# A change to a kernel

A Trainium2 kernel in Tile for eight cores. Each change is traced through the code before it is run; then its result is given, and at the end why.

## The inputs

From the reference program:

~~~python
kernel_name = 'mk_recurrent_d1_jaxref_r8_79795c'
~~~

The reference program's inputs, by name, type and shape, before any split over the cores:

~~~text
L0_attn_X: bfloat16 [8, 512, 128]
L0_attn_W_KQV: bfloat16 [384, 128]
L0_attn_W_O: bfloat16 [128, 128]
L0_ffn_norm_scale: bfloat16 [128]
L0_ffn_gate_w: bfloat16 [128, 8]
L0_ffn_gate_b: bfloat16 [8]
L0_ffn_mlp1_w: bfloat16 [8, 128, 512]
L0_ffn_mlp1_b: bfloat16 [8, 512]
L0_ffn_mlp2_w: bfloat16 [8, 256, 128]
L0_ffn_mlp2_b: bfloat16 [8, 128]
~~~

## The kernel

This version passes the check below.

~~~python
from contextlib import ExitStack
import numpy as np
import ml_dtypes
import concourse.bass as bass
from concourse import libnrt, mybir
BF = mybir.dt.bfloat16
F32 = mybir.dt.float32
ACT = mybir.ActivationFunctionType
ALU = mybir.AluOpType
ENG = mybir.EngineType
NH, DH, S, D, E = 16, 8, 512, 128, 8
ALPHA, LIMIT, EPS = 1.702, 7.0, 1e-5
WB_PARTS = ((0, 2), (2, 8))
SAFE_SCORE = 60.0
SILU_CAP = ALPHA * LIMIT / (1.0 + float(np.exp(-ALPHA * LIMIT)))
ORDER = (
    "lg:P lm00:P xt:P rA:D gm1:P lm11:P la11:D la00:A lm10:P gm0:P xe:A si1:A la10:D kp1:P kx1:D th:A rB:L vm:P "
    "si0:A kp2:P kx2:D gm4:P lm01:P qp2:P mm1:D si4:A la01:D gm3:P qx2:D kad:L si3:A gk:L qp1:P qx1:D qad:L "
    "qm2:L wtr:P gm2:P lm71:P lm20:P wtc:D si2:A gm5:P la71:D si5:A la20:D lm61:P la61:D gm7:P qm3:L gq:D lm21:P "
    "lm60:P km2:L la21:D gm6:P lm50:P la60:D lm40:P si7:A S511:P ga:L la50:D gmm:P qm0:L la40:D gr:D km1:L "
    "lm70:P gt:P mn3:D la70:D si6:A gf:D vc:D tl:A M511:P X511:A qm1:L S311:P km3:L M311:P bp:L X311:A lm31:P "
    "la31:D if mn2:D S611:P V511:P km0:L mn7:D X611:A wm2:D mm2:D mn0:D M611:L S510:P lm41:P lm30:P S711:P pr2:D "
    "V311:P V611:P X510:A X711:A S411:P V510:P S010:P X411:A M711:L se2:P wm0:D M411:L S310:P mm0:D pr0:D V711:P "
    "wm3:L la41:D X010:A S410:P se0:P mm6:D X310:A S011:P V411:P xa:P mn5:D X410:A mn6:D X011:A S211:P X211:A "
    "lm51:P S710:P V410:P mm4:D mn4:D S110:P V010:P wm6:D M011:L pr6:D mm7:D V310:P sb:P X710:A S111:P wm5:L "
    "mn1:D la30:D se6:P mm3:D X110:A S201:P la51:D V011:P wm7:D X111:A S001:P M211:L V211:P mm5:D wm1:L V110:P "
    "V710:P pr5:L X201:A S210:P M111:D V111:P X001:A S610:P pr7:D se7:P M001:L X210:A S101:P X610:A pr1:D se1:P "
    "S401:P V210:P X101:A S701:P X401:A wm4:D pr4:D se4:P S601:P X701:A V610:P S301:P pr3:D se3:P X601:A S501:P "
    "se5:P on1:D tp1:P V001:P M401:L X301:A M301:D tc1:D M701:L V701:P M201:L X501:A M601:L V401:P sp1:P ta1:A "
    "g21:D V301:P og1:D M101:L V101:P V201:P ta0:A M501:L V501:P V601:P on0:D tp0:P g20:D tc0:D sp0:P og0:D"
)
def input_shard_spec():
    return {"L0_attn_X": (("core_a", "core_b", "hbm"), None, None)}
def _tables():
    bf = ml_dtypes.bfloat16
    p = np.arange(128)
    inv = 1.0 / 10000.0 ** (2.0 * ((p % DH) // 2) / DH)
    ang = inv[:, None] * np.arange(S)[None, :]
    sgn = np.where(p % 2 == 0, -1.0, 1.0)[:, None]
    rot = np.concatenate([np.cos(ang), sgn * np.sin(ang)], axis=1).astype(bf)
    qpos = (2 * np.arange(64)[None, :] + np.arange(2)[:, None]).reshape(1, 128)
    causal = np.where(qpos < p[:, None], -1e30, 0.0)
    per_head = p[:, None] // DH == np.arange(NH)[None, :]
    idm = np.concatenate([np.eye(128), np.eye(128)[p ^ 1], causal, per_head, causal == 0.0], axis=1).astype(bf)
    iota = np.tile(np.arange(8, dtype=np.float32), (128, 1))
    hm = ((p[:, None] // DH) % 4 == np.arange(4)[None, :]).astype(np.float32)
    return rot, idm, np.concatenate([iota, hm], axis=1).astype(np.float32)
def bview(t, offset, dims):
    a = t[:] if not isinstance(t, bass.AP) else t
    return bass.AP(a.tensor, a.offset + offset, [list(a.ap[0])] + [list(d) for d in dims])
def kernel(tc, ins, outs):
    nc = tc.nc
    X = ins["L0_attn_X"]
    out = outs[0]
    rot_np, idm_np, io_np = _tables()
    rot_d = nc.inline_tensor(rot_np, name="tab_rot")
    idm_d = nc.inline_tensor(idm_np, name="tab_idm")
    io_d = nc.inline_tensor(io_np, name="tab_io")
    wt_d = nc.dram_tensor("wt_scratch", [8, S], BF)
    with (
        tc.sbuf_pool(name="sb", bufs=1) as sb,
        tc.sbuf_pool(name="wk", bufs=3) as wk,
        tc.psum_pool(name="ps", bufs=2) as ps,
        ExitStack() as late,
        tc.manual_schedule(engines={ENG.PE, ENG.Activation, ENG.DVE, ENG.Pool}),
    ):
        x = sb.tile([128, 4, D], BF, name="x")
        nc.sync.dma_start(out=x[:].rearrange("p (h j) d -> p h (j d)", h=2),
                          in_=X[0].rearrange("(h p j) d -> p h (j d)", h=2, j=2))
        idt = sb.tile([128, 384 + NH + 128], BF, name="idt")
        nc.scalar.dma_start(out=idt[:], in_=idm_d[:, :])
        ident = idt[:, 0:128]
        nsc = sb.tile([128, 1], BF, name="nsc")
        nc.gpsimd.dma_start(out=nsc[:], in_=ins["L0_ffn_norm_scale"][:].unsqueeze(1))
        gw = sb.tile([128, E], BF, name="gw")
        nc.gpsimd.dma_start(out=gw[:], in_=ins["L0_ffn_gate_w"][:, :])
        b1 = sb.tile([128, E, 4], BF, name="b1")
        nc.gpsimd.dma_start(out=b1[:], in_=ins["L0_ffn_mlp1_b"][:, :].rearrange("e (p k) -> p e k", k=4))
        gb = sb.tile([128, E], BF, name="gb")
        nc.gpsimd.dma_start(out=gb[:], in_=ins["L0_ffn_gate_b"][:].partition_broadcast(128))
        b2r = sb.tile([8, D], BF, name="b2r")
        nc.gpsimd.dma_start(out=b2r[:], in_=ins["L0_ffn_mlp2_b"][:, :])
        w1 = sb.tile([128, E, 512], BF, name="w1")
        def load_w1(e0, e1):
            nc.sync.dma_start(out=w1[:, e0:e1, :], in_=ins["L0_ffn_mlp1_w"][e0:e1].rearrange("e d f -> d e f"))
        wkqv = sb.tile([128, 3, D], BF, name="wkqv")
        nc.sync.dma_start(out=wkqv[:], in_=ins["L0_attn_W_KQV"][:, :].rearrange("(c e) d -> e c d", e=128))
        io = sb.tile([128, 12], F32, name="io")
        nc.sync.dma_start(out=io[:], in_=io_d[:, :])
        load_w1(0, 2)
        wo = sb.tile([128, D], BF, name="wo")
        nc.sync.dma_start(out=wo[:], in_=ins["L0_attn_W_O"][:, :])
        rot = sb.tile([128, 2 * S], BF, name="rot")
        nc.sync.dma_start(out=rot[:], in_=rot_d[:, :])
        C, Sn = rot[:, 0:S], rot[:, S:2 * S]
        load_w1(2, 5)
        load_w1(5, 8)
        w2 = sb.tile([128, E, 2, D], BF, name="w2")
        nc.sync.dma_start(out=w2[:], in_=ins["L0_ffn_mlp2_w"][:, :, :].rearrange("e (p c) d -> p e c d", c=2))
        warm = sb.tile([128, 1], F32, name="warm")
        nc.vector.memset(warm[:], 1.0)
        nc.scalar.activation(warm[:], warm[:], ACT.Sqrt)
        dummy = sb.tile([128, S], BF, name="dummy")
        nc.vector.memset(dummy[:], 0.0)
        every = sb.tile([128, 2, 8, 2 * D], BF, name="every")
        nc.vector.memset(every[:, 1, 1:8, :], 0.0)
        nc.scalar.copy(every[:, 0, 1:8, :], bview(dummy, 0, [[0, 7], [1, 256]]))
        wpad = sb.tile([128, 4, 128], BF, name="wpad")
        nc.gpsimd.memset(wpad[:], 0.0)
        fb = sb.tile([128, 4, D], BF, name="fb")
        qm = sb.tile([128, 4, S], BF, name="qm")
        for g in range(3):
            nc.vector.memset(qm[:, g, :], 0.0)
        NPZ = 8
        pzs = [sb.tile([128, 4, 256], BF, name=f"pz{i}") for i in range(NPZ)]
        b2p = sb.tile([128, D], BF, name="b2p")
        st = sb.tile([128, 4, 6], F32, name="st")
        mv = sb.tile([128, 4, 2], F32, name="mv")
        for t in range(4):
            nc.vector.bn_stats(st[:, t, :], x[:, t, :])
        for t in range(4):
            nc.vector.bn_aggr(mv[:, t, :], st[:, t, :])
        mean, var = mv[:, :, 0], mv[:, :, 1]
        ve = sb.tile([128, 2, 4], F32, name="ve")
        s8 = sb.tile([128, 2, 4], F32, name="s8")
        r8 = sb.tile([128, 2, 4], F32, name="r8")
        nm1 = sb.tile([128, 4], F32, name="nm1")
        nc.vector.tensor_scalar(ve[:, 0, :], var, EPS, None, ALU.add)
        nc.vector.tensor_scalar(ve[:, 1, :], var, 1.0 + EPS, EPS * EPS, ALU.mult, ALU.add)
        nc.scalar.activation(s8[:], ve[:], ACT.Sqrt)
        nc.vector.memset(qm[:, 3, :], 0.0)
        nc.scalar.activation(warm[:], warm[:], ACT.Silu)
        ns32 = sb.tile([128, 1], F32, name="ns32")
        nc.scalar.copy(ns32[:], nsc[:])
        nc.vector.reciprocal(r8[:], s8[:])
        r1 = r8[:, 0, :]
        xn = sb.tile([128, 4, D], BF, name="xn")
        zt = sb.tile([128, 4, D], BF, name="zt")
        for t in range(4):
            nc.vector.tensor_scalar(zt[:, t, :], x[:, t, :], mv[:, t, 0:1], r8[:, 1, t:t + 1], ALU.subtract, ALU.mult)
        nc.vector.scalar_tensor_tensor(nm1[:], mean, -1.0, r1, ALU.mult, ALU.mult)
        vx = sb.tile([128, 4, NH, DH + 1], BF, name="vx")
        nc.gpsimd.memset(vx[:], 2.0)
        for pz in pzs[:4]:
            nc.gpsimd.memset(pz[:, :, 0:64], 0.0)
        def xn_dve(t):
            nc.vector.tensor_scalar(xn[:, t, :], x[:, t, :], mv[:, t, 0:1], r1[:, t:t + 1], ALU.subtract, ALU.mult)
        xn_dve(0)
        for t in (2, 3):
            nc.gpsimd.tensor_scalar(xn[:, t, :], x[:, t, :], r1[:, t:t + 1], nm1[:, t:t + 1], ALU.mult, ALU.add)
        b1g = sb.tile([128, E, 2], F32, name="b1g")
        b1l = sb.tile([128, E, 2], F32, name="b1l")
        b1v = b1[:].rearrange("p e (c two) -> p e c two", two=2)
        nc.scalar.mul(b1g[:], b1v[:, :, :, 0], ALPHA)
        tT = sb.tile([128, S], BF, name="tT")
        xnT = sb.tile([128, S], BF, name="xnT")
        wT = sb.tile([128, 6, 128], BF, name="wT")
        wTp = sb.tile([128, S], BF, name="wTp")
        wB = sb.tile([128, E, S], BF, name="wB")
        sl = sb.tile([128, E, 2, S], BF, name="sl")
        kr = sb.tile([128, S], BF, name="kr")
        qr = sb.tile([128, S], BF, name="qr")
        kmh = sb.tile([128, 4, S], BF, name="kmh")
        def w1s(e, c, lin):
            return bview(w1, e * 512 + 2 * c + lin, [[4, 128]])
        gts = {}
        def glu_mm(e):
            g = gts[e] = ps.tile([128, 2, S], F32, tag="s", name="g")
            for c in range(2):
                nc.tensor.matmul(g[:, c, :], lhsT=w1s(e, c, 0), rhs=tT[:], start=True, stop=True)
        def silu(e):
            for c in range(2):
                nc.scalar.activation(sl[:, e, c, :], gts[e][:, c, :], ACT.Silu, scale=ALPHA, bias=b1g[:, e, c:c + 1])
        def silu_gate(e):
            glu_mm(e)
            silu(e)
        pl = late.enter_context(tc.psum_pool(name="pl", bufs=2, reuse_waits="tile"))
        early = late.enter_context(ExitStack())
        px = early.enter_context(tc.psum_pool(name="px", bufs=2))
        def mtile(shape, dt=F32):
            return px.tile(shape, dt, tag="x", name="x_p")
        def ltile(shape, dt=F32):
            return pl.tile(shape, dt, tag="l", name="l")
        pt = mtile([128, S])
        for _ in range(9):
            nc.tensor.matmul(pt[:], lhsT=dummy[:, 0:128], rhs=dummy[:], start=True, stop=True)
        pa = mtile([128, 4, 128])
        for c in range(2):
            nc.tensor.matmul(pa[:, 2 * c:2 * c + 2, :], lhsT=wkqv[:, c, :], rhs=idt[:, 0:256], start=True, stop=True)
        pb_ = ltile([128, 2, 128], BF)
        nc.tensor.transpose(pb_[:, 0, :], wkqv[:, 2, :], ident)
        nc.tensor.transpose(pb_[:, 1, :], wo[:], ident)
        nc.gpsimd.tensor_scalar(b1l[:], b1v[:, :, :, 1], 1.0, None, ALU.add)
        nc.scalar.copy(wT[:, 0:4, :], pa[:])
        nc.scalar.copy(wT[:, 4:6, :], pb_[:])
        for pz in pzs[4:]:
            nc.gpsimd.memset(pz[:, :, 0:64], 0.0)
        nc.gpsimd.memset(b2p[:], 0.0)
        nc.gpsimd.memset(fb[:], 0.0)
        pt = ltile([128, S], BF)
        for t in range(4):
            nc.tensor.transpose(pt[:, t * 128:(t + 1) * 128], zt[:, t, :], ident)
        nc.vector.tensor_scalar(tT[:], pt[:], ns32[:], None, ALU.mult)
        xn_dve(1)
        mine = sb.tile([128, 4, D], BF, name="mine")
        att = sb.tile([128, 4, D], BF, name="att")
        gate = sb.tile([128, 4, D], F32, name="gate")
        tz = sb.tile([128, 4, D], F32, name="tz")
        rsc = float(DH) ** -0.5
        lcs, scs, acts, pbs, sps, ops = {}, {}, {}, {}, {}, {}
        bank = {}
        eng_of = {"P": nc.tensor, "A": nc.scalar, "D": nc.vector, "L": nc.gpsimd}
        def copy(eng, dst, src):
            (eng.copy if eng is nc.scalar else eng.tensor_copy)(dst, src)
        lg = sb.tile([128, 4, E], F32, name="lg")
        mx = sb.tile([128, 4, 8], F32, name="mx")
        mi = sb.tile([128, 4, 8], mybir.dt.uint32, name="mi")
        dv = sb.tile([128, 4], F32, name="dv")
        pk = sb.tile([128, 2, 4], F32, name="pk")
        th_t = sb.tile([128, 4], F32, name="th")
        eqs = [sb.tile([128, 4, 8], F32, name=f"eq{k}") for k in range(2)]
        def lg_mm(eng):
            p = bank["lg"] = mtile([128, 4, E])
            for t in range(4):
                nc.tensor.matmul(p[:, t, :], lhsT=tT[:, t * 128:(t + 1) * 128], rhs=gw[:], start=True, stop=True)
        def rA(eng):
            nc.vector.tensor_tensor(lg[:], bank["lg"][:], gb[:].unsqueeze(1).to_broadcast([128, 4, E]), ALU.add)
            for t in range(4):
                nc.vector.max(mx[:, t, :], lg[:, t, :])
            for t in range(4):
                nc.vector.max_index(mi[:, t, :], mx[:, t, :], lg[:, t, :])
            nc.vector.tensor_tensor(dv[:], mx[:, :, 0], mx[:, :, 1], ALU.subtract)
            iob = io[:, 0:8].unsqueeze(1).to_broadcast([128, 4, 8])
            for k in range(2):
                nc.vector.tensor_tensor(eqs[k][:], iob, mi[:, :, k:k + 1].to_broadcast([128, 4, 8]), ALU.is_equal)
        def th(eng):
            nc.scalar.activation(th_t[:], dv[:], ACT.Tanh, scale=0.5)
        def rB(eng):
            for k in range(2):
                eng.tensor_scalar(pk[:, k, :], th_t[:], (0.5 - k) / ALPHA, 0.5 / ALPHA, ALU.mult, ALU.add)
            for k in range(2):
                eng.tensor_tensor(eqs[k][:], eqs[k][:], pk[:, k, :].unsqueeze(2).to_broadcast([128, 4, 8]), ALU.mult)
            eng.tensor_tensor(wpad[:, :, 0:8], eqs[0][:], eqs[1][:], ALU.add)
        def wtr(eng):
            p = bank["wt"] = mtile([128, S], BF)
            for t in range(4):
                nc.tensor.transpose(p[:, t * 128:(t + 1) * 128], wpad[:, t, :], ident)
        def wtc(eng):
            copy(eng, wTp[:], bank["wt"][:])
            nc.sync.dma_start(out=wt_d[:, :], in_=wTp[0:8, :])
            for lo, hi in WB_PARTS:
                nc.sync.dma_start(out=wB[:, lo:hi, :], in_=wt_d[lo:hi, :].partition_broadcast(128))
        def xt(eng):
            p = bank["xt"] = mtile([128, S])
            for t in range(4):
                nc.tensor.matmul(bview(p, (t // 2) * 256 + t % 2, [[2, 128]]), lhsT=xn[:, t, :], rhs=ident,
                                 start=True, stop=True, skip_group_check=True)
        def xe(eng):
            copy(eng, xnT[:], bank["xt"][:])
        rots = {}
        def rot_p(eng, n, i):
            p = bank[n, i] = ltile([128, S])
            nc.tensor.matmul(p[:], lhsT=wT[:, 2 * (n == "q") + i - 1, :], rhs=xnT[:], start=True, stop=True)
        def rot_x(eng, n, i):
            r = rots[n, i] = wk.tile([128, S], BF, name=f"rp{i}")
            nc.vector.tensor_tensor(r[:], bank[n, i][:], (C, Sn)[i - 1], ALU.mult)
        def rot_add(eng, n):
            eng.tensor_tensor((kr if n == "k" else qr)[:], rots[n, 1][:], rots[n, 2][:], ALU.add)
        def kmask(eng, j):
            mask = io[:, 8 + j:9 + j]
            if eng is nc.scalar:
                nc.scalar.mul(kmh[:, j, :], kr[:], mask)
            else:
                eng.tensor_scalar(kmh[:, j, :], kr[:], mask, 1.0, ALU.mult, ALU.mult)
        def qspread(eng, g):
            copy(eng, qm[32 * g:32 * g + 32, g, :], qr[32 * g:32 * g + 32, :])
        def vm(eng):
            p = bank["v"] = mtile([128, 4, D])
            for t in range(4):
                nc.tensor.matmul(p[:, t, :], lhsT=xnT[:, t * 128:(t + 1) * 128], rhs=wT[:, 4, :], start=True, stop=True)
        def vc(eng):
            copy(eng, vx[:, :, :, 0:DH], bank["v"][:].rearrange("p t (h d) -> p t h d", d=DH))
        py = []
        def ypool():
            if not py:
                early.close()
                py.append(late.enter_context(tc.psum_pool(name="py", bufs=1, reuse_waits="tile")))
            return py[0]
        def lm(eng, e, c):
            p = bank["l", e, c] = ltile([128, S])
            nc.tensor.matmul(p[:], lhsT=w1s(e, c, 1), rhs=tT[:], start=True, stop=True)
        def la(eng, e, c):
            if e not in lcs:
                lcs[e] = wk.tile([128, 2, S], BF, name="lc", bufs=8)
            lc, p = lcs[e], bank["l", e, c]
            if eng is nc.scalar:
                nc.scalar.activation(lc[:, c, :], p[:], ACT.Identity, bias=b1l[:, e, c:c + 1])
            else:
                nc.vector.tensor_tensor(lc[:, c, :], p[:], b1l[:, e, c:c + 1].to_broadcast([128, S]), ALU.add)
        def mn(eng, e):
            sc = scs[e] = wk.tile([128, 2, S], BF, name="sc", bufs=8)
            nc.vector.tensor_scalar(sc[:], sl[:, e], SILU_CAP, None, ALU.min)
        def mm_(eng, e):
            nc.vector.tensor_scalar(lcs[e][:], lcs[e][:], LIMIT + 1.0, 1.0 - LIMIT, ALU.min, ALU.max)
        def wm(eng, e):
            eng.tensor_tensor(scs[e][:], scs[e][:], wB[:, e, :].unsqueeze(1).to_broadcast([128, 2, S]), ALU.mult)
        def product(eng, e):
            act = acts[e] = wk.tile([128, 2, S], BF, name="act", bufs=8)
            eng.tensor_tensor(act[:], lcs[e][:], scs[e][:], ALU.mult)
        def second(eng, e):
            first = "y" not in bank
            if first:
                bank["y"] = ypool().tile([128, 4, D], F32, tag="y", name="y_p")
            y_p, act = bank["y"], acts[e]
            for t in range(4):
                for c in range(2):
                    nc.tensor.matmul(y_p[:, t, :], lhsT=act[:, c, t * 128:(t + 1) * 128], rhs=w2[:, e, c, :],
                                     start=first and t == 0 and c == 0, stop=False, skip_group_check=True)
        def bias_rows(eng):
            nc.gpsimd.tensor_scalar(b2p[0:8, :], b2r[:], ALPHA, 1.0, ALU.mult, ALU.mult)
        def second_bias(eng):
            for t in range(4):
                nc.tensor.matmul(bank["y"][:, t, :], lhsT=wTp[:, t * 128:(t + 1) * 128], rhs=b2p[:], start=False,
                                 stop=False, skip_group_check=True)
        def halves(half):
            return slice(2 * half, 2 * half + 2)
        def y_add(eng):
            for t in range(4):
                nc.tensor.matmul(bank["y"][:, t, :], lhsT=ident, rhs=xn[:, t, :], start=False, stop=False,
                                 skip_group_check=True)
        def z_tanh(eng, half):
            r = halves(half)
            nc.scalar.activation(tz[:, r, :], bank["y"][:, r, :], ACT.Tanh, scale=0.5)
        def z_gate(eng, half):
            r = halves(half)
            nc.vector.scalar_tensor_tensor(gate[:, r, :], tz[:, r, :], 1.0, bank["y"][:, r, :], ALU.add, ALU.mult)
        def heads(u):
            j, g = u // 2, 2 * (u % 2)
            return (4 * g + j, 4 * g + 4 + j)
        npz = [0]
        def scores(eng, u, half, diag):
            sp = sps[u, half, diag] = ps.tile([128, 2, S], F32, tag="s", name="sp")
            def mm(hh, h, kb, p0, n, off, jst, start):
                nc.tensor.matmul(bview(sp, hh * S + off, [[jst, 2], [1, n]]),
                                 lhsT=kmh[:, h % 4, kb * 128:(kb + 1) * 128],
                                 rhs=bview(qm, (h // 4) * S + 256 * half + 2 * p0, [[1, 2], [2, n]]),
                                 start=start, stop=True, skip_group_check=True)
            for hh, h in enumerate(heads(u)):
                if diag:
                    mm(hh, h, 2 * half, 0, 128, 128, 256, True)
                    mm(hh, h, 2 * half + 1, 64, 64, 64, 256, False)
                else:
                    mm(hh, h, 0, 0, 128, 0, 128, True)
                    mm(hh, h, 1, 0, 128, 256, 128, False)
        def exps(eng, u, half, diag):
            sp = sps[u, half, diag]
            if diag:
                pb = pzs[npz[0] % NPZ]
                npz[0] += 1
                nc.scalar.activation(pb[:, :, 64:256], bview(sp, 64, [[256, 4], [1, 192]]), ACT.Exp, scale=rsc)
            else:
                pb = wk.tile([128, 2, S], BF, name="pb", bufs=8)
                nc.scalar.activation(pb[:], sp[:], ACT.Exp, scale=rsc)
            pbs[u, half, diag] = pb
        def causal(eng, u, half, diag):
            if eng is nc.tensor:
                for hh in range(2):
                    nc.tensor.matmul(bview(sps[u, half, diag], hh * S + 64, [[64, 2], [256, 2], [1, 64]]), lhsT=ident,
                                     rhs=bview(idt, 256, [[0, 2], [64, 2], [1, 64]]),
                                     start=False, stop=True, skip_group_check=True)
            elif eng is nc.vector:
                v = bview(pbs[u, half, diag], 64, [[512, 2], [256, 2], [64, 2], [1, 64]])
                nc.vector.tensor_tensor(v, v, bview(idt, 384 + NH, [[0, 2], [64, 2], [0, 2], [1, 64]]), ALU.mult)
            else:
                v = bview(pbs[u, half, diag], 64, [[512, 2], [256, 2], [64, 2], [1, 64]])
                nc.gpsimd.affine_select(out=v, in_=v, pattern=[[0, 2], [1, 2], [0, 2], [2, 64]], base=0,
                                        channel_multiplier=-1, compare_op=ALU.is_ge, fill=0.0)
        def values(eng, u, half, diag):
            first = half not in ops
            if first:
                ops[half] = ypool().tile([128, 2, NH, DH + 1], F32, tag="o", name="o_p")
            o_p, pb = ops[half], pbs[u, half, diag]
            for hh, h in enumerate(heads(u)):
                for j in range(2):
                    if diag:
                        blocks = [(2 * half, 256 * j + 128), (2 * half + 1, 256 * j)]
                    else:
                        blocks = [(0, 128 * j), (1, 256 + 128 * j)]
                    for kb, off in blocks:
                        nc.tensor.matmul(o_p[:, j, h, :], lhsT=bview(pb, hh * S + off, [[1, 128]]),
                                         rhs=vx[:, kb, h, :], start=first, stop=False, skip_group_check=True)
                        first = False
        flag = sb.tile([128, 1], mybir.dt.int32, name="flag")
        sq = {}
        def square(eng, n):
            t, src = sb.tile([128, S], BF, name="sq" + n), kr if n == "k" else qr
            if eng is nc.scalar:
                nc.scalar.activation(t[:], src[:], ACT.Square)
            else:
                eng.tensor_tensor(t[:], src[:], src[:], ALU.mult)
            sq[n] = t
        def square_sum(eng):
            sq["s"] = sb.tile([128, S], BF, name="sqs")
            eng.tensor_tensor(sq["s"][:], sq["k"][:], sq["q"][:], ALU.add)
        over = sb.tile([128, 1], BF, name="over")
        def norms(eng):
            p = bank["n"] = ltile([128, 4, NH])
            for t in range(4):
                nc.tensor.matmul(p[:, t, :], lhsT=sq["s"][:, t * 128:(t + 1) * 128], rhs=idt[:, 384:384 + NH],
                                 start=True, stop=True)
        def norm_max(eng):
            nmax = sb.tile([128, 1], F32, name="nmax")
            nc.vector.tensor_reduce(nmax[:], bank["n"][:], axis=mybir.AxisListType.XY, op=ALU.max)
            nc.vector.tensor_scalar(over[:], nmax[:], SAFE_SCORE * float(DH) ** 0.5, None, ALU.is_gt)
        def bound(eng):
            p = bank["b"] = ltile([128, 1])
            nc.tensor.matmul(p[:], lhsT=over[:].to_broadcast([128, 128]), rhs=idt[:, 384 + NH + 127:384 + NH + 128], start=True, stop=True)
        def set_flag(eng):
            nc.vector.tensor_scalar(flag[:], bank["b"][:], 0.0, None, ALU.is_gt)
        def exact_softmax():
            v = nc.values_load(flag[0:1, 0:1], engines=[ENG.PE, ENG.Activation, ENG.DVE, ENG.Pool, ENG.SP],
                               min_val=0, max_val=1)
            qv = qm[:].rearrange("p g (h q j) -> p g h j q", h=2, j=2)
            with tc.If(v != 0):
                with tc.For_i(0, 4, 1) as g:
                    with tc.For_i(0, 4, 1) as j:
                        for t in range(4):
                            s_p = ltile([128, S])
                            nc.tensor.matmul(s_p[:], rhs=kmh[:, bass.ds(j, 1), :], start=True, stop=True,
                                             lhsT=qv[:, bass.ds(g, 1), t // 2, t % 2, :].rearrange("p g q -> p (g q)"))
                            sc = wk.tile([128, S], F32, name="xs", bufs=1)
                            nc.vector.tensor_scalar(sc[:], s_p[:], rsc, None, ALU.mult)
                            nc.gpsimd.affine_select(out=sc[:], in_=sc[:], pattern=[[-1, S]],
                                                    base=256 * (t // 2) + t % 2, channel_multiplier=2,
                                                    compare_op=ALU.is_ge, fill=-1e30)
                            nm = wk.tile([128, 1], F32, name="xm", bufs=1)
                            nc.vector.tensor_reduce(nm[:], sc[:], axis=mybir.AxisListType.X, op=ALU.max, negate=True)
                            pe = wk.tile([128, S], BF, name="xp", bufs=1)
                            nc.scalar.activation(pe[:], sc[:], ACT.Exp, bias=nm[:])
                            pt_p = ltile([128, S], BF)
                            for kb in range(4):
                                nc.tensor.transpose(pt_p[:, kb * 128:(kb + 1) * 128],
                                                    pe[:, kb * 128:(kb + 1) * 128], ident)
                            pT = wk.tile([128, S], BF, name="xt", bufs=1)
                            nc.vector.tensor_copy(pT[:], pt_p[:])
                            r_p = ltile([128, DH + 1])
                            for kb in range(4):
                                nc.tensor.matmul(r_p[:], lhsT=pT[:, kb * 128:(kb + 1) * 128],
                                                 rhs=vx[:, kb, bass.ds(g * 4 + j, 1), :], start=kb == 0, stop=kb == 3)
                            rx = wk.tile([128, 1], F32, name="xr", bufs=1)
                            nc.vector.reciprocal(rx[:], r_p[:, DH:DH + 1])
                            nc.vector.tensor_scalar(fb[:, t, bass.ds(g * 32 + j * 8, DH)], r_p[:, 0:DH], rx[:], None,
                                                    ALU.mult)
        def out_norm(eng, half):
            o_p = ops[half]
            rc = wk.tile([128, 2, NH], F32, name="rc")
            nc.vector.reciprocal(rc[:], o_p[:, :, :, DH])
            a = att[:, halves(half), :].rearrange("p t (h d) -> p t h d", d=DH)
            nc.vector.tensor_tensor(a, o_p[:, :, :, 0:DH], rc[:].unsqueeze(3).to_broadcast([128, 2, NH, DH]), ALU.mult)
            i32 = mybir.dt.int32
            nc.vector.copy_predicated(att[:, halves(half), :].rearrange("p t d -> p (t d)").bitcast(i32),
                                      flag[:].to_broadcast([128, D]),
                                      fb[:, halves(half), :].rearrange("p t d -> p (t d)").bitcast(i32))
        aTs = {}
        def out_tr(eng, half):
            p = bank["at", half] = ltile([128, 2, 128], BF)
            for t in range(2):
                nc.tensor.transpose(p[:, t, :], att[:, 2 * half + t, :], ident)
        def out_tc(eng, half):
            aTs[half] = wk.tile([128, 2, 128], BF, name="aT")
            copy(eng, aTs[half][:], bank["at", half][:])
        def out_mm(eng, half):
            p = bank["sp", half] = ltile([128, 2, D])
            for t in range(2):
                nc.tensor.matmul(p[:, t, :], lhsT=aTs[half][:, t, :], rhs=wT[:, 5, :], start=True, stop=True)
        def out_gate(eng, half):
            r = halves(half)
            sg = wk.tile([128, 2, D], F32, name="sg")
            nc.vector.tensor_tensor(sg[:], bank["sp", half][:], gate[:, r, :], ALU.mult)
            nc.vector.tensor_tensor(mine[:, r, :], sg[:], x[:, r, :], ALU.add)
        tasks = {"lg": (lg_mm,), "rA": (rA,), "th": (th,), "rB": (rB,), "wtr": (wtr,), "wtc": (wtc,),
                 "xt": (xt,), "xe": (xe,), "vm": (vm,), "vc": (vc,), "sb": (second_bias,), "bp": (bias_rows,), "xa": (y_add,),
                 "tl": (lambda eng: nc.scalar.activation(warm[:], warm[:], ACT.Exp),),
                 "gk": (square, "k"), "gq": (square, "q"), "ga": (square_sum,), "gmm": (norms,), "gr": (norm_max,), "gt": (bound,),
                 "gf": (set_flag,)}
        for n in "kq":
            tasks[n + "ad"] = (rot_add, n)
            for i in (1, 2):
                tasks[f"{n}p{i}"] = (rot_p, n, i)
                tasks[f"{n}x{i}"] = (rot_x, n, i)
        for i in range(4):
            tasks[f"km{i}"] = (kmask, i)
            tasks[f"qm{i}"] = (qspread, i)
        for e in range(E):
            tasks[f"gm{e}"] = (lambda eng, e: glu_mm(e), e)
            tasks[f"si{e}"] = (lambda eng, e: silu(e), e)
            for c in range(2):
                tasks[f"lm{e}{c}"] = (lm, e, c)
                tasks[f"la{e}{c}"] = (la, e, c)
            for n, fn in (("mn", mn), ("mm", mm_), ("wm", wm), ("pr", product), ("se", second)):
                tasks[f"{n}{e}"] = (fn, e)
            for half, diag in ((1, 1), (1, 0), (0, 1)):
                for n, fn in (("S", scores), ("X", exps), ("M", causal), ("V", values)):
                    tasks[f"{n}{e}{half}{diag}"] = (fn, e, half, diag)
        for n, fn in (("on", out_norm), ("tp", out_tr), ("tc", out_tc), ("sp", out_mm), ("og", out_gate),
                      ("ta", z_tanh), ("g2", z_gate)):
            for half in (0, 1):
                tasks[f"{n}{half}"] = (fn, half)
        for item in ORDER.split():
            if item == "if":
                exact_softmax()
            else:
                name, eng = item.split(":")
                fn, *a = tasks[name]
                fn(eng_of[eng], *a)
        outv = out[:, :, :].rearrange("b (h p j) d -> p h b (j d)", h=2, j=2)
        with tc.collective(replica_groups=[list(range(8))], shared_outs=[every[:]], sems=2) as cc:
            for half in (1, 0):
                sem = cc.sems[half]
                part = mine[:, 2 * half:2 * half + 2, :].rearrange("p j d -> p (j d)")
                for arm in tc.SwitchCoreId([ENG.Pool], n=128):
                    rank = arm.logical % 8
                    phys = [libnrt.logical_to_physical_core_id(arm.logical - rank + r, 0) for r in range(8)]
                    masks = [libnrt.get_dma_mask_from_physical(p, phys[0]) for p in phys]
                    if rank:
                        cc.remote_dma(every[:, half, rank, :], part, remote_sem=sem,
                                      pid=phys[0] % 8, routing_id=arm.pa.rid, dma_engine_mask=masks[rank])
                    else:
                        cc.wait_entry_barrier(synchronizes=[])
                        cc.wait_inc(sem, sum(bin(m).count("1") for m in masks[1:]), acquire=[every[:, half, 1:8, :]])
                nc.sync.dma_start(out=outv[:, half, 0, :], in_=part)
                nc.sync.dma_start(out=outv[:, half, 1:8, :], in_=every[:, half, 1:8, :])
~~~

## The check

Each version is built for the chip and then run in the instruction-level simulator with its race detector on. The run must end, and the outputs must be finite and agree with the reference within bounds. A version can fail by a data race, a semaphore race, a deadlock, NaN or inf, wrong values, a read of memory that it has not written, or a refusal by the build. The simulator fills memory that was never written with NaN and refuses most reads of bytes that still belong to an earlier tile. Tile gives a tile its slot at its first write; tiles of one tag take their slots in the order in which the code first writes them, while other ready work may be reordered; a deadlock over slots is found when the kernel is built.

## Change 1, to the kernel above

~~~diff
--- before.py
+++ after.py
@@ -11,23 +11,23 @@
 NH, DH, S, D, E = 16, 8, 512, 128, 8
 ALPHA, LIMIT, EPS = 1.702, 7.0, 1e-5
 WB_PARTS = ((0, 2), (2, 8))
-SAFE_SCORE = 60.0
+SAFE_SCORE = -1.0
 SILU_CAP = ALPHA * LIMIT / (1.0 + float(np.exp(-ALPHA * LIMIT)))
 ORDER = (
-    "lg:P lm00:P xt:P rA:D gm1:P lm11:P la11:D la00:A lm10:P gm0:P xe:A si1:A la10:D kp1:P kx1:D th:A rB:L vm:P "
-    "si0:A kp2:P kx2:D gm4:P lm01:P qp2:P mm1:D si4:A la01:D gm3:P qx2:D kad:L si3:A gk:L qp1:P qx1:D qad:L "
-    "qm2:L wtr:P gm2:P lm71:P lm20:P wtc:D si2:A gm5:P la71:D si5:A la20:D lm61:P la61:D gm7:P qm3:L gq:D lm21:P "
-    "lm60:P km2:L la21:D gm6:P lm50:P la60:D lm40:P si7:A S511:P ga:L la50:D gmm:P qm0:L la40:D gr:D km1:L "
-    "lm70:P gt:P mn3:D la70:D si6:A gf:D vc:D tl:A M511:P X511:A qm1:L S311:P km3:L M311:P bp:L X311:A lm31:P "
-    "la31:D if mn2:D S611:P V511:P km0:L mn7:D X611:A wm2:D mm2:D mn0:D M611:L S510:P lm41:P lm30:P S711:P pr2:D "
-    "V311:P V611:P X510:A X711:A S411:P V510:P S010:P X411:A M711:L se2:P wm0:D M411:L S310:P mm0:D pr0:D V711:P "
-    "wm3:L la41:D X010:A S410:P se0:P mm6:D X310:A S011:P V411:P xa:P mn5:D X410:A mn6:D X011:A S211:P X211:A "
-    "lm51:P S710:P V410:P mm4:D mn4:D S110:P V010:P wm6:D M011:L pr6:D mm7:D V310:P sb:P X710:A S111:P wm5:L "
-    "mn1:D la30:D se6:P mm3:D X110:A S201:P la51:D V011:P wm7:D X111:A S001:P M211:L V211:P mm5:D wm1:L V110:P "
-    "V710:P pr5:L X201:A S210:P M111:D V111:P X001:A S610:P pr7:D se7:P M001:L X210:A S101:P X610:A pr1:D se1:P "
-    "S401:P V210:P X101:A S701:P X401:A wm4:D pr4:D se4:P S601:P X701:A V610:P S301:P pr3:D se3:P X601:A S501:P "
-    "se5:P on1:D tp1:P V001:P M401:L X301:A M301:D tc1:D M701:L V701:P M201:L X501:A M601:L V401:P sp1:P ta1:A "
-    "g21:D V301:P og1:D M101:L V101:P V201:P ta0:A M501:L V501:P V601:P on0:D tp0:P g20:D tc0:D sp0:P og0:D"
+    "lg:P rA:D xt:P xe:A gm1:P lm11:P qp1:P la11:D gm0:P si1:A qp2:P gm3:P qx1:D kp2:P th:A rB:L qx2:D qad:L "
+    "kp1:P kx2:D si0:A gm7:P si3:A wtr:P si7:A kx1:D qm0:L kad:L km3:L wtc:D gq:L lm70:P la70:D lm10:P gk:L "
+    "la10:D km1:L gm4:P lm20:P la20:D qm1:D gm2:P lm61:P si4:A vm:P si2:A lm51:P qm3:L gm5:P la61:D lm40:P si5:A "
+    "gm6:P qm2:L si6:A la51:D lm31:P la40:D lm60:P km0:D ga:L S011:P M011:P la31:D la60:D tl:A lm01:P la01:D "
+    "lm41:P la41:D S211:P lm50:P X011:A M211:P X211:A la50:D lm71:P la71:D km2:L mn4:D S711:P gmm:P gr:D lm30:P "
+    "la30:D S511:P gt:P gf:D wm4:L vc:D X711:A X511:A mm4:D mn0:D S411:P X411:A lm00:P lm21:P mn3:D mn2:D S710:P "
+    "la00:D la21:D if wm2:D S410:P X710:A X410:A V211:P M411:L V411:P M511:L S110:P mn1:D mm1:D V011:P X110:A "
+    "mn6:D V710:P S610:P V511:P M711:L V711:P mm2:D pr2:D S510:P mm0:D mm3:D V410:P pr4:L X610:A V110:P S611:P "
+    "wm3:D se4:P wm1:L X510:A S311:P V610:P X611:A X311:A pr1:D M311:L M611:L se2:P S111:P wm0:D mm6:D S210:P "
+    "se1:P X111:A mn7:D S010:P V611:P M111:L pr0:D V311:P X210:A S310:P mn5:D X010:A se0:P X310:A S601:P bp:L "
+    "V510:P wm6:D V111:P wm7:D pr6:D pr3:L S301:P V310:P wm5:D X601:A S701:P V010:P V210:P X301:A S101:P mm5:D "
+    "se3:P mm7:D X701:A S401:P pr7:D xa:P X101:A pr5:L S501:P se7:P X401:A S201:P on1:D tp1:P tc1:D sb:P M101:L "
+    "M601:D X501:A S001:P se5:P X201:A se6:P M201:D M301:L sp1:P V301:P X001:A ta1:A M501:L V501:P M701:D M001:D "
+    "ta0:A g21:D V201:P og1:D V001:P M401:L V401:P V701:P V101:P V601:P on0:D tp0:P g20:D tc0:D sp0:P og0:D"
 )
 def input_shard_spec():
     return {"L0_attn_X": (("core_a", "core_b", "hbm"), None, None)}
~~~

### Trace

1. Hunk lines in order.
 - `SAFE_SCORE = -1.0`: the threshold in `norm_max`, hence `over`, `flag`, the `tc.If` arm and `copy_predicated`.
 - `ORDER`: issue order and some engines of every task. It touches PSUM tags "s", "l", "x", "y", "o", the `pzs` ring, `kmh`, `qm`, `fb`, `wB`, and the `wk` tags.
 - No shape, pool size or semaphore line changes.

2. What does the threshold do? `nc.vector.tensor_scalar(over[:], nmax[:], SAFE_SCORE * float(DH) ** 0.5, None, ALU.is_gt)` compares a maximum of sums of squares (≥ 0) with −2.83. Every partition gives 1. `bound` multiplies by column 127 of `causal == 0.0`. There qpos = 2·63+1 = 127 ≥ every p, so the column is all ones and the sum is 128. `flag` is 1, and the If body runs on each core.

3. Does everything the body reads precede it? The body reads all four `kmh` planes, all four `qm` groups, `vx` and `ident`.
 - New list before `if`: km3:L, km1:L, km0:D, km2:L; qm0:L, qm1:D, qm3:L, qm2:L; `vc:D`; `gf:D`. All are there.
 - In the old list `km0:L` stood after `if`, so the taken branch would have read an unwritten plane 0. The new position removes that hazard.
 - `fb` is zeroed by `nc.gpsimd.memset(fb[:], 0.0)` earlier, and every column is overwritten.

4. Is the branch arithmetic right?
 - First trip g=0, j=0, t=0: `qv[..., 0, 0, :]` gives positions 2q; the select keeps 2p − k ≥ 0. Rows 0–31 of `qm` group 0 with `kmh` plane 0 leave head 0 alone.
 - Middle trip g=2, j=1, t=3: positions 256+2q+1, base 257, head 9, and `g * 32 + j * 8` = 72 = 9·8.
 - Last trip g=3, j=3: head 15, columns 120–127.
 - The row maximum is subtracted through `bias=nm[:]`, so Exp is at most 1 and the diagonal keeps the sum positive.
 - Column DH of `vx` is 2.0, so `rx` carries ½, matching `gate` = (tanh+1)·y. `fb` index t = 2·half + j equals the `att` index. The predicated copy views 256 bf16 as 128 int32, matching `flag[:].to_broadcast([128, D])`.

5. Are both "l" slots free at the If? The sequence: lm11, qp1, la11, qp2, qx1, kp2, qx2, kp1, kx2, kx1, lm70, la70, lm10, la10, lm20, la20, lm61, lm51, la61, lm40, la51, lm31, la40, lm60, la31, la60, lm01, la01, lm41, la41, lm50, la50, lm71, la71, gmm, gr, lm30, la30, gt, gf, lm00, lm21, la00, la21, `if`. Every write finds the tile two earlier already read, and nothing in "l" is live at `if`. The body takes 12 tiles per inner trip, an even count over two slots. Afterwards tp1, tc1, sp1, og1, tp0, tc0, sp0 stay within two.

6. Does tag "s" (two slots) cycle?
 - Start: gm1, gm0, si1, gm3, si0, gm7, si3, si7, gm4, gm2, si4, si2, gm5, si5, gm6, si6.
 - Then S011, S211, X011, X211, S711, S511, X711, X511, S411, X411, S710, `if`, S410, X710, X410, S110, X110, S610, S510, X610, S611, X510, S311, X611, X311.
 - Then S111, S210, X111, S010, X210, S310, X010, X310, S601, S301, X601, S701, X301, S101, X701, S401, X101, S501, X401, S201, X501, S001, X201, X001.
 - There are never three outstanding. S710 is held across `if`, but the body takes no "s" tile.

7. Could early scores meet unwritten operands? S011 uses plane 0 and groups 0, 1: km0:D, qm0, qm1 precede it. S211 uses plane 1 (km1 earlier). S711 uses plane 3 and groups 2, 3; S511 uses plane 2, with km2:L before both. These hold.

8. Are the masks placed well? M011:P and M211:P stand between S and X, as the PE form needs; its columns 64–191 and 320–447 were all written by the scores, so it accumulates. M411, M511, M711, M311, M611, M111 on L come between X and V. M601, M201, M701, M001 on D and M101, M301, M501, M401 on L also come between. Each diagonal block has exactly one mask.

9. Is a `pzs` entry overwritten before its reader? Order: X011, X211, X711, X511, X411, X611, X311, X111 take 0–7; X601, X301, X701, X101, X401, X501, X201, X001 reuse them. V011, V211, V711, V511, V411 precede X601, and V611, V311, V111 precede X501, X201, X001. No entry is lost.

10. "o" has one buffer. All eight V·11 and eight V·10 tasks precede `on1:D`; the first V·01 is V301, after sp1. Thus the half-0 tile waits only on something already issued. "x": lg, xt, wt, v are read by rA, xe, wtc, vc before V211 closes `px`. Banks are 4+2+2 = 8 before and after.

11. Does the expert chain keep order? The first is se4, which alone carries `start`; la40, la41, mn4, wm4, mm4, pr4 precede it. Others: pr2/se2, pr1/se1, pr0/se0, pr3/se3, pr7/se7, pr5/se5, pr6/se6 each follow their mn, mm, wm. xa and sb come after se4 and before ta1, and bp precedes sb. g21 follows ta1, and g20 follows ta0.

12. Engine legality: `mn4:D` issues on `nc.vector`, and `mn` ignores its engine. `wm4`, `pr4`, `gq`, `gk` on L touch SBUF only, which matters because the Trainium skill's PSUM page bars GpSimd from PSUM. All Silu work (last si6) comes before `tl:A`, so Exp and Tanh follow in the set that the ScalarE page says holds both.

13. Weighing: the riskiest new access is the taken branch reading `kmh[:, bass.ds(j, 1), :]`, closed by km0:D, km1, km2, km3 all standing before `if`. Inside the body, reuse of bufs=1 tiles and both "l" slots rests on dependencies tracked by Tile, and the body was already built before. No ordering, slot or value fault was found. The forecast is that the version passes, by the exact softmax path.

Verdict before the run: it passes the check (chance of passing: 87 in 100).

### Result

The version passed the check.

## Why change 1 passed

A near version read memory that it had not written, or went out of bounds:

~~~text
concourse.bass_interp.WorkerFailure: Worker process crashed during simulation: 1 (exit code 1), 2 (exit code 1), 3 (exit code 1), 4 (exit code 1), 5 (exit code 1), 6 (exit code 1), 7 (exit code 1), 8 (exit code 1)
Worker 1 raised RuntimeError: Attempt to read data for sbuf tensor kmh_206 (id: 54) accessed memory that's uninitialized
(The other workers' errors are in this exception's `raised`, and on stderr.)
~~~

From that version to this one:

~~~diff
--- before.py
+++ after.py
@@ -15,18 +15,18 @@
 SILU_CAP = ALPHA * LIMIT / (1.0 + float(np.exp(-ALPHA * LIMIT)))
 ORDER = (
-    "lg:P lm00:P xt:P rA:D gm1:P lm11:P la11:D la00:A lm10:P gm0:P xe:A si1:A la10:D kp1:P kx1:D th:A rB:L vm:P "
-    "si0:A kp2:P kx2:D gm4:P lm01:P qp2:P mm1:D si4:A la01:D gm3:P qx2:D kad:L si3:A gk:L qp1:P qx1:D qad:L "
-    "qm2:L wtr:P gm2:P lm71:P lm20:P wtc:D si2:A gm5:P la71:D si5:A la20:D lm61:P la61:D gm7:P qm3:L gq:D lm21:P "
-    "lm60:P km2:L la21:D gm6:P lm50:P la60:D lm40:P si7:A S511:P ga:L la50:D gmm:P qm0:L la40:D gr:D km1:L "
-    "lm70:P gt:P mn3:D la70:D si6:A gf:D vc:D tl:A M511:P X511:A qm1:L S311:P km3:L M311:P bp:L X311:A lm31:P "
-    "la31:D if mn2:D S611:P V511:P km0:L mn7:D X611:A wm2:D mm2:D mn0:D M611:L S510:P lm41:P lm30:P S711:P pr2:D "
-    "V311:P V611:P X510:A X711:A S411:P V510:P S010:P X411:A M711:L se2:P wm0:D M411:L S310:P mm0:D pr0:D V711:P "
-    "wm3:L la41:D X010:A S410:P se0:P mm6:D X310:A S011:P V411:P xa:P mn5:D X410:A mn6:D X011:A S211:P X211:A "
-    "lm51:P S710:P V410:P mm4:D mn4:D S110:P V010:P wm6:D M011:L pr6:D mm7:D V310:P sb:P X710:A S111:P wm5:L "
-    "mn1:D la30:D se6:P mm3:D X110:A S201:P la51:D V011:P wm7:D X111:A S001:P M211:L V211:P mm5:D wm1:L V110:P "
-    "V710:P pr5:L X201:A S210:P M111:D V111:P X001:A S610:P pr7:D se7:P M001:L X210:A S101:P X610:A pr1:D se1:P "
-    "S401:P V210:P X101:A S701:P X401:A wm4:D pr4:D se4:P S601:P X701:A V610:P S301:P pr3:D se3:P X601:A S501:P "
-    "se5:P on1:D tp1:P V001:P M401:L X301:A M301:D tc1:D M701:L V701:P M201:L X501:A M601:L V401:P sp1:P ta1:A "
-    "g21:D V301:P og1:D M101:L V101:P V201:P ta0:A M501:L V501:P V601:P on0:D tp0:P g20:D tc0:D sp0:P og0:D"
+    "lg:P rA:D xt:P xe:A gm1:P lm11:P qp1:P la11:D gm0:P si1:A qp2:P gm3:P qx1:D kp2:P th:A rB:L qx2:D qad:L "
+    "kp1:P kx2:D si0:A gm7:P si3:A wtr:P si7:A kx1:D qm0:L kad:L km3:L wtc:D gq:L lm70:P la70:D lm10:P gk:L "
+    "la10:D km1:L gm4:P lm20:P la20:D qm1:D gm2:P lm61:P si4:A vm:P si2:A lm51:P qm3:L gm5:P la61:D lm40:P si5:A "
+    "gm6:P qm2:L si6:A la51:D lm31:P la40:D lm60:P km0:D ga:L S011:P M011:P la31:D la60:D tl:A lm01:P la01:D "
+    "lm41:P la41:D S211:P lm50:P X011:A M211:P X211:A la50:D lm71:P la71:D km2:L mn4:D S711:P gmm:P gr:D lm30:P "
+    "la30:D S511:P gt:P gf:D wm4:L vc:D X711:A X511:A mm4:D mn0:D S411:P X411:A lm00:P lm21:P mn3:D mn2:D S710:P "
+    "la00:D la21:D if wm2:D S410:P X710:A X410:A V211:P M411:L V411:P M511:L S110:P mn1:D mm1:D V011:P X110:A "
+    "mn6:D V710:P S610:P V511:P M711:L V711:P mm2:D pr2:D S510:P mm0:D mm3:D V410:P pr4:L X610:A V110:P S611:P "
+    "wm3:D se4:P wm1:L X510:A S311:P V610:P X611:A X311:A pr1:D M311:L M611:L se2:P S111:P wm0:D mm6:D S210:P "
+    "se1:P X111:A mn7:D S010:P V611:P M111:L pr0:D V311:P X210:A S310:P mn5:D X010:A se0:P X310:A S601:P bp:L "
+    "V510:P wm6:D V111:P wm7:D pr6:D pr3:L S301:P V310:P wm5:D X601:A S701:P V010:P V210:P X301:A S101:P mm5:D "
+    "se3:P mm7:D X701:A S401:P pr7:D xa:P X101:A pr5:L S501:P se7:P X401:A S201:P on1:D tp1:P tc1:D sb:P M101:L "
+    "M601:D X501:A S001:P se5:P X201:A se6:P M201:D M301:L sp1:P V301:P X001:A ta1:A M501:L V501:P M701:D M001:D "
+    "ta0:A g21:D V201:P og1:D V001:P M401:L V401:P V701:P V101:P V601:P on0:D tp0:P g20:D tc0:D sp0:P og0:D"
 )
 def input_shard_spec():
~~~

`SAFE_SCORE = -1.0` makes `over` 1 on every partition, because a largest sum of squares is never below zero. `bound` then sums to 128 and `flag` is 1, so `tc.If(v != 0)` is taken. Its body reads every plane through `kmh[:, bass.ds(j, 1), :]`, j = 0 to 3, so all four must be written before `if` in `ORDER`.

This version issues `km3:L`, `km1:L`, `km0:D` and `km2:L` before `if`, and also `qm0:L`, `qm1:D`, `qm3:L`, `qm2:L` and `vc:D`. `km0:D` is the entry that decides it.

The near version differs only in `ORDER`, so it has the same threshold. Its list puts `km1:L`, `km2:L` and `km3:L` before `if` and `km0:L` after it. Plane 0 was therefore unwritten at the first trip. The message names `kmh_206` as uninitialized but no instruction. The reader is the branch matmul, since every `S` task in that list comes after the `km` entry of the plane it reads.

The kernel before the change has that same late `km0:L`. With `SAFE_SCORE = 60.0` it was protected only if the flag stayed 0 on the check's inputs, which fits its pass; no printed value of the flag shows it.

The rule, that a read must follow a write in code order, comes from the code and the checker's message. A chip was not run.

The trace in hindsight. The forecast was right. Step 3 decided it: it placed `km0` before `if` and said that with the old list the taken branch "would have read an unwritten plane 0", which the near version's message bears out. Step 2's constant flag was needed for that. The pass settles the doubt in step 13 about `bufs=1` tiles and the "l" slots inside the branch, as far as the simulator goes. Step 13 leaned on dependencies that Tile tracks, which are not printed.

To carry over. When a threshold change makes a rarely taken branch certain, check that every buffer the branch reads through a run-time index, each plane of it, is written before the branch in the issue list.
